# A change to a kernel

A Trainium2 kernel in raw Bass. Each change is traced through the code before it is run; then its result is given, and at the end why.

## The inputs

The reference program's inputs, by name, type and shape:

~~~text
x: float32 [4, 256, 256]
ctx_512: float32 [4, 256, 64]
L0_xattn_W0: float32 [8, 64, 32]
L0_xattn_a_self0: float32 [8, 32]
L0_xattn_a_neigh0: float32 [8, 32]
L0_xattn_b0: float32 [8, 32]
L0_xattn_W1: float32 [8, 256, 32]
L0_xattn_a_self1: float32 [8, 32]
L0_xattn_a_neigh1: float32 [8, 32]
L0_xattn_b1: float32 [8, 32]
L0_ffn_gate_w: float32 [16, 256]
L0_ffn_w_gate: float32 [16, 256, 176]
L0_ffn_w_up: float32 [16, 256, 176]
L0_ffn_w_down: float32 [16, 176, 256]
L0_ffn_sw_gate: float32 [256, 352]
L0_ffn_sw_up: float32 [256, 352]
L0_ffn_sw_down: float32 [352, 256]
L1_xattn_Wq: float32 [2048, 256]
L1_xattn_w_kc_q: float32 [16, 128, 192]
L1_xattn_w_kc_kv: float32 [16, 128, 64]
L1_xattn_W_qr: float32 [16, 192, 64]
L1_xattn_W_kr: float32 [16, 64, 64]
L1_xattn_Wo: float32 [256, 2048]
L1_ffn_w13: float32 [1408, 256]
L1_ffn_w2: float32 [256, 704]
L1_ffn_norm_w: float32 [704]
~~~

## The kernel

This version passes the check below. Parts that the changes do not touch are left out, as marked.

~~~python
from contextlib import ExitStack
import numpy as np
import concourse.bass as bass
from concourse import mybir
F32 = mybir.dt.float32
F16 = mybir.dt.float16
BF16 = mybir.dt.bfloat16
U32 = mybir.dt.uint32
ALU = mybir.AluOpType
ACT = mybir.ActivationFunctionType
AX_X = mybir.AxisListType.X
P = 128
B, S, D = 4, 256, 256
T = B * S
NT = T // P
TB = S // P
KT = D // P
CD = 64
GH, GO = 8, 32
E, TOPK, IE, CAP = 16, 4, 176, 128
IS = 352
AH, AK, AQ, AR = 16, 128, 192, 64
HID = 704
LN_EPS, RMS_EPS = 1e-5, 1e-5
MASK = 1e10
BIG = 3.0e38
ROUND = 1.5 * 2.0 ** 23
# ... lines 28 to 44 stand in the diff
def build(nc, a, out):
    ctx = ExitStack()
    with ctx:
        def sb(name, shape, dt=F32):
            return ctx.enter_context(nc.sbuf_tensor(name, shape, dt))
        def sem(name):
            return ctx.enter_context(nc.semaphore(name))
        bank = [ctx.enter_context(nc.psum_tensor(f"bank{i}", [P, 512], F32)) for i in range(8)]
        X = sb("X", [P, NT, D])
        ident = sb("ident", [P, P])
        identh = sb("identh", [P, P], BF16)
        half = sb("half", [P, 2])
        xlnT = sb("xlnT", [P, KT, T])
        bnst = sb("bnst", [P, TB, 6])
        mv = sb("mv", [P, TB, 2])
        veps = sb("veps", [P, TB])
        rstd = sb("rstd", [P, TB])
        xln = sb("xln", [P, TB, D])
        Nw = sb("Nw", [P, KT, AH * CD])
        Pw = sb("Pw", [P, AH // 2, D])
        work = sb("work", [P, 19200])
        place = [0]
        def at(shape, rows=P, dt=F32):
            n = int(np.prod(shape)) * (1 if dt is F32 else 0.5)
            lo = place[0]
            place[0] += int(n)
            assert place[0] <= 19200, place[0]
            x = work[0:rows, lo:place[0]]
            x = x if dt is F32 else x.bitcast(dt)
            names = "abcd"[:len(shape)]
            return x.rearrange(f"p ({' '.join(names)}) -> p {' '.join(names)}", **dict(zip(names[1:], shape[1:])))
        ctxT = at([T], CD)
        w0 = at([1, D], CD)
        w1 = at([KT, D])
        w0T = at([KT, CD])
        w1T = at([KT, D])
        cols = sb("cols", [P, 2, 3, KT])
        blockmask = sb("blockmask", [P, KT, GH])
        pickrow = sb("pickrow", [P, 8])
        place32, place16, place3 = sb("place32", [P, 2, 16]), sb("place16", [P, 16]), sb("place3", [P, 3])
        abd = at([2, KT, P])
        wrow = [at([1, P], CD), at([KT, P])]
        hi = at([S], dt=BF16)
        left = at([S])
        mid = at([S], dt=BF16)
        parts = at([S], dt=BF16)
        selfs = at([2, 2, S], dt=BF16)
# ... lines 92 to 105 stand in the diff
        gwT = sb("gwT", [P, KT, E])
        Lp = sb("Lp", [P, NT, E + TOPK])
        top8 = sb("top8", [P, NT, 8])
        rep = sb("rep", [P, NT, E + TOPK])
        sel = sb("sel", [P, NT, E])
        selb = sb("selb", [P, NT, E], BF16)
        prob = sb("prob", [P, NT, E])
        wgt = sb("wgt", [P, NT, E])
        ssum = sb("ssum", [P, NT])
        srec = sb("srec", [P, NT])
        keep = sb("keep", [P, NT, E])
        slotf = sb("slotf", [P, NT, E])
        slotv = sb("slotv", [P, NT, E], F16)
        key = sb("key", [P, NT, E])
        rowof = sb("rowof", [P, E])
        keytop = sb("keytop", [P, NT, 8])
        idx = sb("idx", [P, NT, TOPK], U32)
        eq = sb("eq", [P, NT, TOPK, E])
        wk = sb("wk", [P, NT, TOPK])
        upper = sb("upper", [P, P], BF16)
        upperf = sb("upperf", [P, P])
# ... lines 127 to 139 left out
        xgT = at([KT, E * CAP])
        kblk = xgT[:, 0, :].rearrange("p (b h s) -> p b h s", b=B, h=2)
        zrow = sb("zrow", [1, D])
        sgs = at([512])
        smid = at([3, 512])
# ... lines 145 to 150 left out
        wg = at([NW, KT, IE])
        wu = at([NW, KT, IE])
        wd = at([NW, 2, D], IH)
# ... lines 154 to 169 left out
        before = place[0]
        disp = at([NT, E, CAP], dt=F16)
        place[0] = before
        w13p = at([3, KT, 2 * HID], dt=BF16)
        w2p = at([3, 6, D], dt=BF16)
        swg = at([KT, IS])
        swu = at([KT, IS])
# ... lines 177 to 231 left out
        bias_ready = sem("bias_ready")
# ... lines 233 to 254 left out
        folded = sem("folded")
        e_mm = sem("e_mm")
        masked = sem("masked")
        d_ready = sem("d_ready")
        dT_done = sem("dT_done")
        e_done = sem("e_done")
        agg_mm = sem("agg_mm")
        agg_evac = sem("agg_evac")
        back_mm = sem("back_mm")
        y_ready = sem("y_ready")
# ... lines 265 to 267 left out
        veps_ready = sem("veps_ready")
        rstd_ready = sem("rstd_ready")
# ... lines 270 to 360 left out
        def _(sp):
# ... lines 362 to 368 left out
            sp.dma_start(ident[:, :], a["ident"]).then_inc(ld_ident, 16)
# ... lines 370 to 422 left out
            with sp.Fori(0, B) as b:
                for t in range(TB):
                    sp.wait_ge(f_out, b * TB + (t + 1) + 1)
                    sp.dma_start(out[bass.ds(b * S + t * P, P), :], yt[:, t, :]).then_inc(st_out[t], 16)
# ... lines 427 to 432 left out
        def _(pe):
# ... lines 434 to 445 left out
            def bias_rows():
                pe.wait_ge(ld_ident, 16)
                for l in range(2):
                    for k in range(KT):
                        c = (l * KT + k) * P
                        mm = pe.matmul(bank[7][:, c:c + P], cols[:, l, 2, k:k + 1].to_broadcast([P, P]), ident[:, :],
                                       start=True, stop=True)
                mm.then_inc(bias_mm, 1)
            def mix_turn(what):
                pe.wait_ge(mix_evac, MIX[what] - 1)
            def features_of(k):
                l, g = k // B, k % B
                return [ctxT[:, g * S:(g + 1) * S]] if l == 0 else [hT[:, g, 0, :], hT[:, g, 1, :]]
# ... lines 459 to 467 left out
            def rows(k):
                l, ft = k // B, features_of(k)
                pe.wait_ge(mix_evac, MIX["weights", 0]) if l else pe.wait_ge(wa_ready, 1)
                if l == 0:
                    pe.wait_ge(ld_ctxT, 16)
                else:
                    pe.wait_ge(mix_evac, MIX["hidden", k - B])
                mix_turn(("rows", k))
                for i in range(l + 1):
                    mm = pe.matmul(bank[5][:, 0:S], wrow[l][:, i, :], ft[i], start=i == 0, stop=i == l)
                mm.then_inc(mix_mm, 1)
            def feat(k):
                l, ft = k // B, features_of(k)
                mix_turn(("feat", k))
                if l == 0:
                    pe.wait_ge(ld_w0, 16)
                    pe.wait_ge(ld_ctxT, 16)
                for t in range(TB):
                    for i in range(l + 1):
                        mm = pe.matmul(bank[5][:, t * D:(t + 1) * D], ft[i][:, t * P:(t + 1) * P],
                                       (w1 if l else w0)[:, i, :], start=i == 0, stop=i == l)
                mm.then_inc(mix_mm, 1)
            def pair_sum(i, t, again):
                k, h = i // GH, i % GH
# ... lines 492 to 503 stand in the diff
                    mm.then_inc(e_mm if again else x_mm, 1)
            def score_transposes(i):
                pe.wait_ge(ld_ident, 16)
                pe.wait_ge(d_ready, 2 * i + 2)
                if i >= 2:
                    pe.wait_ge(e_done, i - 1)
# ... lines 510 to 523 stand in the diff
                                  featS[:, k % 2, m, (4 * c + j) * GO:(4 * c + j + 1) * GO],
                                  ET[:, q % 2, j, m * S:(m + 1) * S], start=m == 0, stop=m == 1,
                                  tile_position=(0, 32 * j))
            def exp_sums(q):
                pe.wait_ge(big_ready, 2)
                for m in range(TB):
                    for j in range(4):
                        mm = pe.matmul(bank[4][32 * j:32 * j + 32, S:2 * S], ones32[:, :],
                                       ET[:, q % 2, j, m * S:(m + 1) * S], start=m == 0, stop=m == 1,
                                       tile_position=(0, 32 * j))
# ... lines 534 to 544 stand in the diff
                pe.wait_ge(h_ready, k + 1)
                mix_turn(("hidden", k))
                for f in range(KT):
                    for t in range(TB):
                        c = f * S + t * P
                        mm = pe.transpose(bank[5][:, c:c + P], Ee[:, k % 2, t, f * P:(f + 1) * P], ident[:, :])
                mm.then_inc(mix_mm, 1)
            def ln_transposes(g):
                pe.wait_ge(xln_ready, 2 * g + 2)
                mix_turn(("normed", g))
                for k in range(KT):
                    for t in range(TB):
                        c = k * S + t * P
                        mm = pe.transpose(bank[5][:, c:c + P], xln[:, t, k * P:(k + 1) * P], ident[:, :])
                mm.then_inc(mix_mm, 1)
# ... lines 560 to 579 stand in the diff
                    elif what == "weights":
                        second_weights()
                    elif what == "feat":
                        feat(k)
                    elif what == "hidden":
                        hidden_transposes(k)
                    else:
                        ln_transposes(k)
            pe.wait_ge(mix_evac, len(MIX))
            pe.wait_ge(ld_ffn0, 16 * 3)
            for c in range(2):
                for k in range(KT):
                    mm = pe.matmul(bank[6 + c][0:E, :], gwT[:, k, :], xlnT[:, k, c * 512:(c + 1) * 512],
                                   start=k == 0, stop=k == 1)
                mm.then_inc(logitT_mm, 1)
            for t in range(NT):
                pe.wait_ge(logitT_evac, t // 4 + 1)
                mm = pe.transpose(bank[5][:, t * E:(t + 1) * E], lgT[:, t * P:(t + 1) * P], ident[0:E, 0:E])
            mm.then_inc(logit_mm, 1)
            pe.wait_ge(ld_attn, 16 * 6)
            for j in range(AJ):
# ... lines 601 to 612 left out
            for q in range(4):
                pe.wait_ge(cT_evac, q + 1)
                for j in (2 * q, 2 * q + 1):
                    for t in range(2):
                        c = (j % 2 * 2 + t) * P
                        mm = pe.transpose(bank[(4, 5, 0, 1)[q]][0:96, c:c + P], cT[:, j, t * 96:(t + 1) * 96],
                                          ident[:, :])
# ... lines 620 to 630 left out
            for q in range(2):
                pe.wait_ge(dT_evac, q + 1)
                for j in range(4 * q, 4 * q + 4):
                    mm = pe.transpose(bank[4 + q][:, j % 4 * P:(j % 4 + 1) * P], dT[:, j, :], ident[:, :])
# ... lines 635 to 651 left out
            for q in range(4):
                pe.wait_ge(nT_evac, q + 1)
                for j in (2 * q, 2 * q + 1):
                    for t in range(2):
                        c = (j % 2 * 2 + t) * P
                        mm = pe.transpose(bank[q][:, c:c + P], nT[:, j, t * P:(t + 1) * P], ident[:, :])
# ... lines 658 to 695 left out
            def att_ln_transposes(b):
                pe.wait_ge(l2_xln, b * 2 + 2)
                pe.wait_ge(q_evac, b * 8 + 1)
                for k in range(KT):
                    for t in range(TB):
                        c = k * S + t * P
                        mm = pe.transpose(bank[6][:, c:c + P], xln[:, t, k * P:(k + 1) * P], ident[:, :])
                mm.then_inc(l2_T_mm, 1)
            def att_queries(b, j, first=False):
# ... lines 705 to 708 left out
                for k in range(KT):
                    mm = pe.matmul(bank[6 + j % 2][:, 0:S], Nw[:, k, j * P:(j + 1) * P], xT3[:, k, :],
                                   start=k == 0, stop=k == 1)
                mm.then_inc(q_mm, 1)
            def att_back_transposes(b, j):
                pe.wait_ge(en2_ready, b * 32 + (4 * j + 4) + 1)
                for h in range(2):
# ... lines 716 to 719 left out
                    for t in range(TB):
                        for m in range(TB):
                            c = m * S + t * P
                            mm = pe.transpose(bank[2 + h][:, c:c + P], E2[:, j % 2, t, h, m * P:(m + 1) * P],
                                              ident[:, :])
# ... lines 725 to 734 left out
            def att_context(b, j):
# ... lines 736 to 739 left out
                for h in range(2):
                    for m in range(TB):
                        mm = pe.matmul(bank[4 + j % 2][h * CD:(h + 1) * CD, 0:S], kvb[:, m, :],
# ... lines 743 to 753 left out
            def kv_transposes(b):
                pe.wait_ge(kvT_ready, 2 * b)
                for t in range(TB):
                    mm = pe.transpose(bank[6][:, t * P:(t + 1) * P],
                                      kvr[:, b * TB + t, :, :].rearrange("p a c -> p (a c)"), ident[:, :])
# ... lines 759 to 881 left out
        def _(act):
            act.sem_inc(exo_ready, 1)
            act.sem_inc(q_evac, 1)
            act.sem_inc(ex2_ready, 1)
            act.sem_inc(et2_act, 1)
            act.sem_inc(f_q2, 1)
            act.sem_inc(f_q2T, 1)
            act.dma_start(w0T[:, :, :], a["w0T"].rearrange("(k p) n -> p k n", p=P)).then_inc(ld_wrow, 16)
            act.dma_start(cols[:, :, :, :], a["cols"].rearrange("p (l i k) -> p l i k", l=2, i=3)).then_inc(ld_wrow, 16)
            act.dma_start(blockmask[:, :, :], a["block"].rearrange("(k p) h -> p k h", p=P)).then_inc(ld_wrow, 16)
            act.dma_start(w1T[:, :, :], a["w1T"].rearrange("(k p) n -> p k n", p=P)).then_inc(ld_w1, 16)
            act.dma_start(w1[:, :, :], a["w1"].rearrange("(k p) n -> p k n", p=P)).then_inc(ld_w1, 16)
            def mix_taken(what, dst, src):
                act.wait_ge(mix_mm, MIX[what])
                act.activation(dst, src, ACT.Copy).then_inc(mix_evac, 1)
            def hi_part(k):
                act.wait_ge(mix_mm, MIX["rows", k])
                if k > 0:
                    act.wait_ge(left_ready, k)
                act.activation(hi[:, :], bank[5][:, 0:S], ACT.Copy).then_inc(hi_ready, 1)
            def feat_copy(k):
                if k >= 2:
                    act.wait_ge(agg_mm, 2 * (k - 1))
# ... lines 905 to 911 stand in the diff
                if q >= 2:
                    act.wait_ge(agg_mm, q - 1)
                act.activation(ET[:, q % 2, i % 4, :], bank[2 + i % 2][:, :], ACT.Exp).then_inc(e_done, 1)
            def agg_copy(q):
                act.wait_ge(agg_mm, q + 1)
                if q >= 2:
                    act.wait_ge(back_mm, q - 1)
                act.activation(aggS[:, q % 2, :], bank[4][:, :], ACT.Copy).then_inc(agg_evac, 1)
            def elu_exp(k):
                act.wait_ge(y_ready, 2 * k + 2)
                if k >= 2:
                    act.wait_ge(h_ready, k - 1)
                if 2 <= k < B + 2:
                    act.wait_ge(mix_mm, MIX["hidden", k - 2])
                if k >= B + 2:
                    act.wait_ge(x1_ready, k - 2 - B + 1)
                act.activation(Ee[:, k % 2, :, :], Y[:, k % 2, :, :], ACT.Exp).then_inc(y_exp, 1)
            act.wait_ge(wa_mm, 1)
# ... lines 930 to 945 stand in the diff
                    elif what == "weights":
                        mix_taken((what, k), wrow[1][:, :, :].rearrange("p f c -> p (f c)"), bank[5][:, 0:KT * P])
                    elif what == "hidden":
                        mix_taken((what, k), hT[:, k, :, :].rearrange("p f s -> p (f s)"), bank[5][:, :])
# ... lines 950 to 958 stand in the diff
            act.wait_ge(route_exp_in, 1)
            act.activation(prob[:, :, :], prob[:, :, :], ACT.Exp).then_inc(route_exp, 1)
            for q in range(4):
                act.wait_ge(cT_mm, q + 1)
                act.activation(cT[:, 2 * q:2 * q + 2, :].rearrange("p j q -> p (j q)"), bank[q][:, 0:2 * AQ],
                               ACT.Copy).then_inc(cT_evac, 1)
            for q in range(4):
                act.wait_ge(c_mm, q + 1)
                act.activation(cQ[:, 2 * q:2 * q + 2, :, :].rearrange("p j t c -> p (j t c)"),
                               bank[(4, 5, 0, 1)[q]][0:96, :], ACT.Copy).then_inc(c_evac, 1)
            for q in range(2):
                act.wait_ge(dT_mm, q + 1)
                act.activation(dT[:, 4 * q:4 * q + 4, :].rearrange("p j k -> p (j k)"), bank[2 + q][:, :],
                               ACT.Copy).then_inc(dT_evac, 1)
            for q in range(2):
                act.wait_ge(d_mm, q + 1)
                act.activation(dK[:, 4 * q:4 * q + 4, :].rearrange("p j c -> p (j c)"), bank[4 + q][:, :],
                               ACT.Copy).then_inc(d_evac, 1)
            for q in range(4):
                act.wait_ge(nT_mm, q + 1)
                act.activation(nT[:, 2 * q:2 * q + 2, :].rearrange("p j d -> p (j d)"), bank[q][:, :],
# ... lines 980 to 1014 left out
            def att_query_evac(b, j, first=False):
# ... lines 1016 to 1018 left out
                act.activation(qT[:, j, :], bank[6 + j % 2][:, 0:S], ACT.Copy).then_inc(q_evac, 1)
# ... lines 1020 to 1024 left out
            def att_exp(b, j, first=False):
# ... lines 1026 to 1028 left out
                for t in range(TB):
                    act.wait_ge(mx_ready, b * 16 + (2 * j + t + 1))
                    for h in range(2):
                        act.activation(E2[:, j % 2, t, h, :], bank[t][:, h * S:(h + 1) * S], ACT.Exp,
# ... lines 1033 to 1040 left out
            def ff_relu(n, g, first=False):
# ... lines 1042 to 1045 left out
                for lo, w, bk in ((0, 512, 0), (512, HID - 512, 2)):
                    act.activation(r1[:, lo:lo + w], bank[3 * g + bk][:, 0:w], ACT.Relu,
                                   scale=is1[:, g:g + 1]).then_inc(f_relu, 1)
# ... lines 1049 to 1063 left out
            for c in range(2):
                for i in range(3):
# ... lines 1066 to 1069 left out
                    if n < B:
                        act.wait_ge(kvT_mm, n + 1)
                        for h in range(2):
                            act.activation(kblk[h * CD:(h + 1) * CD, n, h, :], bank[6][h * CD:(h + 1) * CD, 0:S],
# ... lines 1074 to 1128 left out
        def _(dve):
# ... lines 1130 to 1147 left out
            def layernorm_stats(b, base, veps_sem, keep_at=None):
# ... lines 1149 to 1154 left out
                dve.tensor_scalar(var, stats[:, :, 1], LN_EPS, None, ALU.add).then_inc(veps_sem, 1)
# ... lines 1156 to 1173 left out
            def row_places():
                dve.wait_ge(ld_ident, 16)
                link(dve.tensor_reduce(place32[:, :, :], ident[:, :].rearrange("p (a o r) -> p o r a", a=4, o=2),
                                       AX_X, ALU.add))
                parts_of = place32[:, :, 0:6].rearrange("p o (g j) -> p o g j", g=2)
                link(dve.tensor_reduce(pickrow[:, 2:6].rearrange("p (o g) -> p o g", o=2), parts_of, AX_X, ALU.add))
                link(dve.tensor_tensor(pickrow[:, 6:8], pickrow[:, 2:4], pickrow[:, 4:6], ALU.add))
                link(dve.tensor_tensor(place16[:, :], place32[:, 0, :], place32[:, 1, :], ALU.add))
                link(dve.tensor_reduce(place3[:, :], place16[:, 0:6].rearrange("p (g j) -> p j g", g=2), AX_X, ALU.add,
                                       negate=True))
                link(dve.tensor_tensor(pickrow[:, 0:1], place3[:, 1:2], place3[:, 2:3], ALU.add))
            def row_weights(l):
                for k in range(KT):
                    spots = abd[:, l, k, :].rearrange("p (m d r) -> p m d r", m=4, d=2)
                    heads = blockmask[:, k, :].rearrange("p (d m) -> p m d", d=2).unsqueeze(3).to_broadcast([P, 4, 2, 3])
                    for i in range(2):
                        dve.tensor_scalar(spots[:, :, :, 3 * i:3 * i + 3], heads, cols[:, l, i, k:k + 1], -1.0, ALU.mult,
                                          ALU.mult).then_inc(abd_ready, 1)
            def split_rows(k):
                dve.wait_ge(hi_ready, k + 1)
                if k > 0:
                    dve.wait_ge(outer_ready, 3 * k)
                dve.scalar_tensor_tensor(left[:, :], hi[:, :], pickrow[:, 0:1], bank[5][:, 0:S], ALU.mult, ALU.add,
                                         ).then_inc(left_ready, 1)
                dve.wait_ge(left_ready, k + 1)
                dve.sem_inc(mix_evac, 1)
                link(dve.tensor_copy(mid[:, :], left[:, :]))
                dve.scalar_tensor_tensor(parts[:, :], mid[:, :], place3[:, 2:3], left[:, :], ALU.mult, ALU.add,
                                         ).then_inc(parts_ready, 1)
            def adjacency(g):
                layernorm_apply(g, 0, rstd_ready, g + 1, maskN[:, g, :, :])
                link(dve.tensor_scalar(maskN[:, g, :, :], maskN[:, g, :, :], 1.0, MASK, ALU.subtract, ALU.mult))
# ... lines 1206 to 1225 stand in the diff
                dve.tensor_tensor(Y[:, k % 2, :, c * P:(c + 1) * P].rearrange("p t (h o) -> p t h o", h=4),
                                  both[:, :, 0:P].rearrange("p t (h o) -> p t h o", h=4),
                                  Ri[:, :, :].unsqueeze(3).to_broadcast([P, TB, 4, GO]), ALU.mult).then_inc(y_ready, 1)
            def last_elu(k):
                g = k - B
                dve.wait_ge(y_exp, k + 1)
                link(dve.tensor_scalar(Ee[:, k % 2, :, :], Ee[:, k % 2, :, :], 1.0, 1.0, ALU.min, ALU.subtract))
                dve.scalar_tensor_tensor(Ee[:, k % 2, :, :], Y[:, k % 2, :, :], 0.0, Ee[:, k % 2, :, :], ALU.max,
                                         ALU.add).then_inc(h_ready, 1)
                dve.wait_ge(h_ready, k + 1)
                xb = X[:, g * TB:(g + 1) * TB, :]
                dve.tensor_tensor(xb, xb, Ee[:, k % 2, :, :], ALU.add).then_inc(x1_ready, 1)
            def keep_rows(g):
                xh = xhi[:, g * TB:(g + 1) * TB, :]
                dve.wait_ge(xln_ready, 2 * g + 2)
                link(dve.tensor_copy(xh, xln[:, :, :]))
                link(dve.tensor_tensor(xlo[:, g * TB:(g + 1) * TB, :], xln[:, :, :], xh, ALU.subtract))
            dve.memset(abd[:, :, :, :], 0.0).then_inc(abd_zero, 1)
            row_places()
            dve.engine_nop().then_inc(pick_ready, 1)
            dve.wait_ge(abd_zero, 1)
            dve.wait_ge(ld_wrow, 16 * 3)
            row_weights(0)
            dve.wait_ge(ld_x[0], 16)
            layernorm_stats(0, 0, veps_ready)
            split_rows(0)
            adjacency(0)
            row_weights(1)
            dve.wait_ge(bias_mm, 1)
            dve.tensor_copy(biasb[:, :, :].rearrange("p l d -> p (l d)"), bank[7][:, :]).then_inc(bias_ready, 1)
            dve.wait_ge(ld_const, 16 * 3)
            dve.wait_ge(ld_ident, 16)
# ... lines 1258 to 1289 stand in the diff
            base = steps[0]
            steps[0] = 0
            dve.wait_ge(big_ready, 6)
            dve.wait_ge(logit_mm, 1)
            link(dve.tensor_copy(Lp[:, :, 0:E], bank[5][:, 0:NT * E].rearrange("p (t e) -> p t e", t=NT)), base)
            for t in range(NT):
                link(dve.max(top8[:, t, :], Lp[:, t, :]), base)
            dve.tensor_tensor(prob[:, :, :], Lp[:, :, 0:E], top8[:, :, 4:5].to_broadcast([P, NT, E]),
                              ALU.subtract).then_inc(route_exp_in, 1)
            for t in range(NT):
                link(dve.match_replace(rep[:, t, :], top8[:, t, :], Lp[:, t, :], -BIG), base)
            link(dve.tensor_scalar(sel[:, :, :], rep[:, :, 0:E], -BIG, None, ALU.is_equal), base)
            dve.tensor_copy(selb[:, :, :], sel[:, :, :]).then_inc(sel_ready, 1)
            dve.wait_ge(route_exp, 1)
            link(dve.tensor_reduce(ssum[:, :], prob[:, :, :], AX_X, ALU.add), base)
            link(dve.reciprocal(srec[:, :], ssum[:, :]), base)
            link(dve.tensor_tensor(prob[:, :, :], prob[:, :, :], srec[:, :].unsqueeze(2).to_broadcast([P, NT, E]),
                                   ALU.mult), base)
            link(dve.tensor_tensor(wgt[:, :, :], prob[:, :, :], sel[:, :, :], ALU.mult), base)
            link(dve.tensor_reduce(ssum[:, :], wgt[:, :, :], AX_X, ALU.add), base)
            link(dve.tensor_scalar(ssum[:, :], ssum[:, :], 1e-20, None, ALU.add), base)
# ... lines 1311 to 1317 left out
            link(dve.tensor_scalar(slotv[:, :, :], slotf[:, :, :], NO_SLOT, None, ALU.add), base)
# ... lines 1319 to 1329 left out
            dve.tensor_scalar(idx[:, :, :], keytop[:, :, 0:TOPK], -1.0, float(ZROW), ALU.mult,
                              ALU.add).then_inc(idx_ready, 1)
# ... lines 1332 to 1336 left out
            link(dve.tensor_reduce(wk[:, :, :], eq[:, :, :, :], AX_X, ALU.add), base)
# ... lines 1338 to 1345 left out
            def combine(t):
                dve.wait_ge(g_ld[t], 16 * TOPK)
                for k in range(TOPK):
                    link(dve.scalar_tensor_tensor(X[:, t, :], gath[:, t * TOPK + k, :], wk[:, t, k:k + 1],
                                                  X[:, t, :], ALU.mult, ALU.add), base)
# ... lines 1351 to 1355 left out
            def split_w2(k):
                rows = min(P, HID - k * P)
                x = w2f[0:rows, k, :]
                for part in range(3):
                    y = w2p[0:rows, part, k, :]
# ... lines 1361 to 1367 left out
            for c in range(2):
                for i in range(3):
                    rows = min(P, IS - i * P)
                    dve.wait_ge(shs_ready, n + 1)
                    dve.wait_ge(shd_mm, c * 4)
                    dve.tensor_tensor(smid[0:rows, i, :], sgs[0:rows, :], bank[2 + n % 2][0:rows, :],
# ... lines 1374 to 1380 left out
                for t in range(4):
                    dve.wait_ge(shd_mm, c * 4 + t + 1)
                    dve.tensor_tensor(X[:, c * 4 + t, :], X[:, c * 4 + t, :], bank[4 + t % 2][:, 0:D],
                                      ALU.add).then_inc(shd_add, 1)
# ... lines 1385 to 1406 left out
            def att_context_evac(b, j):
                dve.wait_ge(cx_mm, b * 8 + (j + 1) + 1)
                dve.wait_ge(o_mm, b + 1)
                dve.tensor_copy(cxT[:, j, :], bank[4 + j % 2][:, 0:S]).then_inc(cx_evac, 1)
# ... lines 1411 to 1415 left out
            def att_add(b):
                dve.wait_ge(o_mm, b + 1 + 1)
                xb = X[:, bass.ds(b * TB, TB), :].rearrange("p t d -> p (t d)")
                dve.tensor_tensor(xb, xb, bank[7][:, :], ALU.add).then_inc(x3_ready, 1)
            def to_integers(tmp, x, scale, base):
                link(dve.tensor_scalar(tmp, x, scale, ROUND, ALU.mult, ALU.add), base)
# ... lines 1422 to 1443 left out
            def ff_mean(n):
                dve.wait_ge(f_sq_ready, n + 1)
                dve.tensor_scalar(msq[:, :], ms[:, :], 1.0 / HID, RMS_EPS, ALU.mult, ALU.add,
# ... lines 1447 to 1458 left out
            def ff_result(n, b, t):
                dve.wait_ge(f_o_mm, n + 1 + 1)
                dve.wait_ge(st_out[t], b * 16 + 16)
                dve.scalar_tensor_tensor(yt[:, t, :], bank[7][:, 0:D], is2[:, t:t + 1], row(b, t), ALU.mult,
                                         ALU.add).then_inc(f_out, 1)
# ... lines 1464 to 1551 left out
        def _(pool):
            pool.sem_inc(en2_ready, 1)
            pool.wait_ge(consts_ready, 1)
            def root(count, veps_sem, rstd_sem, src=None, dst=None):
                pool.wait_ge(veps_sem, count)
                src = veps[:, :] if src is None else src
                dst = rstd[:, :] if dst is None else dst
                pool.tensor_tensor(dst, src, half[:, 0:src.shape[1]], ALU.pow).then_inc(rstd_sem, 1)
            def outer_rows(k):
                pool.wait_ge(pick_ready, 1)
                pool.wait_ge(parts_ready, k + 1)
                if k >= 2:
                    pool.wait_ge(e_mm, GH * (k - 1))
                for odd in range(2):
                    pool.tensor_scalar(selfs[:, k % 2, odd, :], parts[:, :], pickrow[:, 2 + 2 * odd:3 + 2 * odd],
                                       pickrow[:, 3 + 2 * odd:4 + 2 * odd], ALU.mult, ALU.add).then_inc(outer_ready, 1)
                pool.tensor_scalar(neighs[:, k % 2, :], parts[:, :], pickrow[:, 7:8], pickrow[:, 6:7], ALU.mult,
                                   ALU.add).then_inc(outer_ready, 1)
            def feat_bias(k):
                pool.wait_ge(bias_ready, 1)
                pool.wait_ge(mix_evac, MIX["feat", k])
                f = featS[:, k % 2, :, :]
                pool.tensor_tensor(f, f, biasb[:, k // B, :].unsqueeze(1).to_broadcast([P, TB, D]), ALU.add,
                                   ).then_inc(feat_ready, 1)
            def elu(k):
                pool.wait_ge(y_exp, k + 1)
                e, y = Ee[:, k % 2, :, :], Y[:, k % 2, :, :]
                pool.tensor_scalar(e, e, 1.0, 1.0, ALU.min, ALU.subtract).then_inc(elu_step, 1)
                pool.tensor_scalar(y, y, 0.0, None, ALU.max).then_inc(elu_step, 1)
                pool.wait_ge(elu_step, 2 * k + 2)
                pool.tensor_tensor(e, e, y, ALU.add).then_inc(h_ready, 1)
                if k >= B:
                    pool.wait_ge(h_ready, k + 1)
                    xb = X[:, (k - B) * TB:(k - B + 1) * TB, :]
                    pool.tensor_tensor(xb, xb, e, ALU.add).then_inc(x1_ready, 1)
# ... lines 1587 to 1605 stand in the diff
            for b in range(B):
                k4 = kv[:, b * TB:(b + 1) * TB, :]
                d4 = kvr[:, b * TB:(b + 1) * TB, 0, :]
                t4 = kvt[:, b * TB:(b + 1) * TB, :]
                H2 = CD // 2
                pool.tensor_tensor(d4, k4, cosd[:, :, :], ALU.mult).then_inc(pool_step, 1)
                pool.tensor_tensor(t4[:, :, 0:H2], k4[:, :, H2:CD], sind[:, :, 0:H2], ALU.mult,
                                   ).then_inc(pool_step, 1)
                pool.tensor_tensor(t4[:, :, H2:CD], k4[:, :, 0:H2], sind[:, :, H2:CD], ALU.mult,
                                   ).then_inc(pool_step, 1)
                pool.wait_ge(pool_step, 5 * b + 3)
                pool.tensor_tensor(d4[:, :, 0:H2], d4[:, :, 0:H2], t4[:, :, 0:H2], ALU.subtract,
                                   ).then_inc(pool_step, 1)
                pool.tensor_tensor(d4[:, :, H2:CD], d4[:, :, H2:CD], t4[:, :, H2:CD], ALU.add,
                                   ).then_inc(pool_step, 1)
            pool.wait_ge(pool_step, 5 * B)
            pool.tensor_copy(kvr[:, :, 1, :], kvr[:, :, 0, :]).then_inc(kvr_ready, 1)
            pool.wait_ge(ld_w13, 16 * 4)
            pool.wait_ge(disp_mm, 8)
            for part in range(3):
                y = w13p[:, part, :, :]
# ... lines 1627 to 1635 left out
            for t in range(NT):
                if t == 6:
                    root(1, l2_veps, l2_rstd)
# ... lines 1639 to 1653 left out
            with pool.Fori(0, B - 1) as b:
                root(b + 2, l2_veps, l2_rstd)
# ... lines 1656 to 1659 left out
            def ff_root(b):
                root(b + 1, f_veps, f_rstd, fveps[:, b, :], fstat[:, b, 4:6])
            def ff_weigh(n, first=False):
# ... lines 1663 to 1670 left out
                root(n + 1, f_ms, f_rms, msq[:, :], rms[:, :])
# ... lines 1672 to 1683 left out
def _layouts(inp):
    f = lambda n: np.asarray(inp[n])
    rows = lambda n: f(n).reshape(T, -1)
    pos = np.arange(S, dtype=np.float32)
    inv = (np.float32(1.0) / np.float32(10000.0) ** (np.arange(0, CD, 2, dtype=np.float32) / np.float32(CD)))
    freqs = pos[:, None] * inv.astype(np.float32)[None, :]
    block = np.zeros((2 * P, GH), np.float32)
    for h in range(GH):
        block[h * GO:(h + 1) * GO, h] = -1.0
    pick = np.zeros((96 + GH, GH), np.float32)
    for r in (0, 64, 96):
        pick[r:r + GH] = np.eye(GH, dtype=np.float32)
    return {
        "x": rows("x"),
        "ctx": rows("ctx_512"),
        "ctxT": rows("ctx_512").T,
# ... lines 1700 to 1715 left out
        "ident": np.eye(P, dtype=np.float32),
# ... lines 1717 to 1723 left out
def kernel(**inputs):
# ... lines 1725 to 1735 left out
    return r.results[0]["out_0"].reshape(B, S, D)
~~~

## The check

Each version is built for the chip and then run in the instruction-level simulator with its race detector on. The run must end, and the outputs must be finite and agree with the reference within bounds. A version can fail by a data race, a semaphore race, a deadlock, NaN or inf, wrong values, a read of memory that it has not written, or a refusal by the build. The simulator fills memory that was never written with NaN and refuses most reads of bytes that still belong to an earlier tile.

## Change 1, to the kernel above

~~~diff
--- before.py
+++ after.py
@@ -28,17 +28,18 @@
 NO_SLOT = 200.0
 ZROW = E * CAP
 HEADS = 2 * B * GH
-TAIL = 24
-XB = (0, 1, 6)
+PAIRS = HEADS // 2
+TAIL = 14
+XB = (0, 1, 6, 7)
 def mix_order():
     at = {0: [("rows", 1)], 1: [("weights", 0)]}
     for k in range(1, 2 * B):
         if k > 1:
-            at.setdefault(GH * k - 10, []).append(("rows", k))
-        at.setdefault(GH * k - 4, []).append(("feat", k))
+            at.setdefault(4 * k - 4, []).append(("rows", k))
+        at.setdefault(4 * k - 2, []).append(("feat", k))
     for k in range(B):
-        at.setdefault(GH * k + 18, []).append(("hidden", k))
-        at.setdefault(GH * (k + B) + 22, []).append(("normed", k))
+        at.setdefault(4 * k + 11, []).append(("hidden", k))
+        at.setdefault(4 * (k + B) + 12, []).append(("normed", k))
     names = [("rows", 0), ("feat", 0)] + [w for s in sorted(at) for w in at[s]]
     return at, {w: n + 1 for n, w in enumerate(names)}
 MIX_AT, MIX = mix_order()
@@ -92,14 +93,14 @@
         neighs = at([2, S], dt=BF16)
         featS = at([2, TB, D])
         biasb = at([2, D])
-        L = at([2, TB, S])
+        L = at([4, TB, S])
         ET = at([2, 4, KT * S])
         aggS = at([2, 2 * S])
         Y = at([2, TB, D])
         Ee = at([2, TB, D])
         hT = at([B, KT, S])
         maskN = Nw[:, :, :].rearrange("p a (c t s) -> p (a c) t s", c=2, t=TB)
-        M = sb("M", [P, 2, TB])
+        M = sb("M", [P, 4, TB])
         Ri = sb("Ri", [P, TB, 4])
         ones32 = sb("ones32", [P, GO])
         place[0] = 0
@@ -492,12 +493,14 @@
                 j = h % 4
                 if t == 0 and not again:
                     pe.wait_ge(outer_ready, 3 * (k + 1))
-                    if i >= 3:
-                        pe.wait_ge(masked, 2 * (i - 2))
+                    if i >= 4:
+                        pe.wait_ge(masked, 2 * (i - 3))
+                    if 2 <= i < 4:
+                        pe.wait_ge(bias_ready, 1)
                 if t == 0 and again:
                     pe.wait_ge(folded, i + 1)
                 r = slice(32 * j, 32 * j + 32)
-                mm = pe.matmul(bank[XB[i % 3]][:, t * S:(t + 1) * S], selfs[r, k % 2, h // 4, t * P:(t + 1) * P],
+                mm = pe.matmul(bank[XB[i % 4]][:, t * S:(t + 1) * S], selfs[r, k % 2, h // 4, t * P:(t + 1) * P],
                                neighs[r, k % 2, :], start=t == 0 and not again, stop=True, tile_position=(32 * j, 0),
                                skip_group_check=True)
                 if t == 1:
@@ -510,14 +513,14 @@
                 for t in range(TB):
                     for m in range(TB):
                         c = m * S + t * P
-                        mm = pe.transpose(bank[2 + i % 2][:, c:c + P], L[:, i % 2, t, m * P:(m + 1) * P], ident[:, :])
+                        mm = pe.transpose(bank[2 + i % 2][:, c:c + P], L[:, i % 4, t, m * P:(m + 1) * P], ident[:, :])
                 mm.then_inc(dT_done, 1)
             def aggregate(q):
                 k, c = q // 2, q % 2
                 pe.wait_ge(e_done, 4 * q + 4)
                 pe.wait_ge(feat_ready, k + 1)
                 if q > 0:
-                    pe.wait_ge(agg_evac, q)
+                    pe.wait_ge(y_ready, q)
                 for m in range(TB):
                     for j in range(4):
                         pe.matmul(bank[4][32 * j:32 * j + 32, 0:S],
@@ -534,11 +537,10 @@
                 mm.then_inc(agg_mm, 1)
             def to_rows(q):
                 pe.wait_ge(agg_evac, q + 1)
-                pe.wait_ge(y_ready, q) if q > 0 else pe.wait_ge(bias_ready, 1)
                 for t in range(TB):
                     for i in range(2):
                         c = t * S + i * P
-                        mm = pe.transpose(bank[7][:, c:c + P], aggS[:, q % 2, i * S + t * P:i * S + (t + 1) * P],
+                        mm = pe.transpose(bank[4][:, c:c + P], aggS[:, q % 2, i * S + t * P:i * S + (t + 1) * P],
                                           ident[:, :])
                 mm.then_inc(back_mm, 1)
             def hidden_transposes(k):
@@ -560,20 +562,22 @@
             rows(0)
             feat(0)
             bias_rows()
-            for s in range(-2, HEADS + TAIL):
-                if 1 <= s <= HEADS:
-                    score_transposes(s - 1)
-                for t in range(TB):
-                    if 0 <= s + 1 < HEADS:
-                        pair_sum(s + 1, t, True)
-                    if s + 2 < HEADS:
-                        pair_sum(s + 2, t, False)
-                if s % 4 == 1 and 5 <= s < HEADS + 5:
-                    aggregate((s - 5) // 4)
-                if s % 4 == 2 and 6 <= s < HEADS + 6:
-                    exp_sums((s - 6) // 4)
-                if s % 4 == 0 and 8 <= s < HEADS + 8:
-                    to_rows((s - 8) // 4)
+            for s in range(-1, PAIRS + TAIL):
+                for t in range(TB):
+                    for i in (2 * s, 2 * s + 1):
+                        if 0 <= i < HEADS:
+                            pair_sum(i, t, True)
+                    for i in (2 * s + 2, 2 * s + 3):
+                        if i < HEADS:
+                            pair_sum(i, t, False)
+                if 2 <= s < PAIRS + 2:
+                    score_transposes(2 * s - 4)
+                    score_transposes(2 * s - 3)
+                if s % 2 == 0 and 4 <= s < PAIRS + 4:
+                    aggregate((s - 4) // 2)
+                    exp_sums((s - 4) // 2)
+                if s % 2 == 1 and 5 <= s < PAIRS + 5:
+                    to_rows((s - 5) // 2)
                 for what, k in MIX_AT.get(s, ()):
                     if what == "rows":
                         rows(k)
@@ -905,7 +909,7 @@
                 mix_taken(("feat", k), featS[:, k % 2, :, :].rearrange("p t d -> p (t d)"), bank[5][:, :])
             def fold(i):
                 act.wait_ge(x_mm, i + 1)
-                act.activation(bank[XB[i % 3]][:, :], bank[XB[i % 3]][:, :], ACT.Relu, scale=-0.8).then_inc(folded, 1)
+                act.activation(bank[XB[i % 4]][:, :], bank[XB[i % 4]][:, :], ACT.Relu, scale=-0.8).then_inc(folded, 1)
             def exponentials(i):
                 q = i // 4
                 act.wait_ge(dT_done, i + 1)
@@ -930,16 +934,21 @@
             act.activation(wrow[0][:, 0, :], bank[0][0:CD, 0:P], ACT.Copy).then_inc(wa_ready, 1)
             hi_part(0)
             feat_copy(0)
-            for s in range(-2, HEADS + TAIL):
-                if 1 <= s <= HEADS:
-                    exponentials(s - 1)
-                if s + 2 < HEADS:
-                    fold(s + 2)
-                if s % 4 == 3 and 7 <= s < HEADS + 7:
-                    agg_copy((s - 7) // 4)
-                k, h = divmod(s - 14, GH)
+            for s in range(-1, PAIRS + TAIL):
+                for i in (2 * s + 2, 2 * s + 3):
+                    if i < HEADS:
+                        fold(i)
+                if s % 2 == 1 and 5 <= s < PAIRS + 5:
+                    agg_copy((s - 5) // 2)
+                if 2 <= s < PAIRS + 2:
+                    exponentials(2 * s - 4)
+                    exponentials(2 * s - 3)
+                k, h = divmod(s - 8, GH // 2)
                 if h == 0 and 0 <= k < 2 * B:
                     elu_exp(k)
+                for what, k in MIX_AT.get(s - 1, ()):
+                    if what == "feat":
+                        feat_copy(k)
                 for what, k in MIX_AT.get(s, ()):
                     if what == "rows":
                         hi_part(k)
@@ -950,9 +959,6 @@
                     elif what == "normed":
                         mix_taken((what, k), xlnT[:, :, k * S:(k + 1) * S],
                                   bank[5][:, :].rearrange("p (k s) -> p k s", k=KT))
-                for what, k in MIX_AT.get(s - 1, ()):
-                    if what == "feat":
-                        feat_copy(k)
             for c in range(2):
                 act.wait_ge(logitT_mm, c + 1)
                 act.activation(lgT[:, c * 512:(c + 1) * 512], bank[6 + c][0:E, :], ACT.Copy).then_inc(logitT_evac, 1)
@@ -1206,20 +1212,20 @@
             def mask_and_shift(i):
                 g = i // GH % B
                 dve.wait_ge(e_mm, i + 1)
-                if i >= 2:
-                    dve.wait_ge(dT_done, i - 1)
-                for t in range(TB):
-                    dve.tensor_tensor_reduce(L[:, i % 2, t, :], bank[XB[i % 3]][:, t * S:(t + 1) * S],
-                                             maskN[:, g, t, :], 1.0, -3.4e38, ALU.add, ALU.max, M[:, i % 2, t:t + 1],
+                if i >= 4:
+                    dve.wait_ge(dT_done, i - 3)
+                for t in range(TB):
+                    dve.tensor_tensor_reduce(L[:, i % 4, t, :], bank[XB[i % 4]][:, t * S:(t + 1) * S],
+                                             maskN[:, g, t, :], 1.0, -3.4e38, ALU.add, ALU.max, M[:, i % 4, t:t + 1],
                                              ).then_inc(masked, 1)
                 for t in range(TB):
                     dve.wait_ge(masked, 2 * i + t + 1)
-                    dve.tensor_scalar(L[:, i % 2, t, :], L[:, i % 2, t, :], M[:, i % 2, t:t + 1], None,
+                    dve.tensor_scalar(L[:, i % 4, t, :], L[:, i % 4, t, :], M[:, i % 4, t:t + 1], None,
                                       ALU.subtract).then_inc(d_ready, 1)
             def normalise_rows(q):
                 k, c = q // 2, q % 2
                 dve.wait_ge(back_mm, q + 1)
-                both = bank[7][:, :].rearrange("p (t w) -> p t w", t=TB)
+                both = bank[4][:, :].rearrange("p (t w) -> p t w", t=TB)
                 link(dve.reciprocal(Ri[:, :, :], both[:, :, P:2 * P:GO]))
                 if k >= 2:
                     dve.wait_ge(h_ready, k - 1)
@@ -1258,32 +1264,33 @@
             dve.tensor_copy(identh[:, :], ident[:, :]).then_inc(big_ready, 1)
             dve.tensor_copy(upper[:, :], upperf[:, :]).then_inc(big_ready, 1)
             dve.tensor_copy(iotah[:, :], iotaf[:, :]).then_inc(big_ready, 1)
-            for s in range(HEADS + TAIL):
-                if s < HEADS:
-                    mask_and_shift(s)
-                if s % 4 == 1 and 9 <= s < HEADS + 9:
-                    normalise_rows((s - 9) // 4)
+            for s in range(PAIRS + TAIL):
+                if s < PAIRS:
+                    mask_and_shift(2 * s)
+                    mask_and_shift(2 * s + 1)
+                if s % 2 == 1 and 5 <= s < PAIRS + 5:
+                    normalise_rows((s - 5) // 2)
                 for what, k in MIX_AT.get(s - 1, ()):
                     if what == "rows":
                         split_rows(k)
-                g = (s + 5) // GH
-                if s % GH == 3 and g < B:
+                g = (s + 3) // (GH // 2)
+                if s % (GH // 2) == 1 and g < B:
                     dve.wait_ge(ld_x[g], 16)
                     layernorm_stats(g, 0, veps_ready)
-                if s % GH == 4 and (s + 4) // GH < B:
-                    adjacency((s + 4) // GH)
-                if s == HEADS + 7:
+                if s % (GH // 2) == 2 and (s + 2) // (GH // 2) < B:
+                    adjacency((s + 2) // (GH // 2))
+                if s == PAIRS + 4:
                     last_elu(2 * B - 1)
-                k, h = divmod(s - 19, GH)
+                k, h = divmod(s - 10, GH // 2)
                 if h == 0 and B <= k < 2 * B:
                     dve.wait_ge(x1_ready, k - B + 1)
                     layernorm_stats(k - B, 0, veps_ready)
-                k, h = divmod(s - 20, GH)
+                k, h = divmod(s - 11, GH // 2)
                 if h == 0 and B <= k < 2 * B:
                     if k > B:
                         dve.wait_ge(mix_mm, MIX["normed", k - B - 1])
                     layernorm_apply(k - B, 0, rstd_ready, B + k - B + 1, xln, xln_ready)
-                k, h = divmod(s - 22, GH)
+                k, h = divmod(s - 12, GH // 2)
                 if h == 0 and B <= k < 2 * B:
                     keep_rows(k - B)
             dve.wait_ge(mix_mm, len(MIX))
@@ -1587,19 +1594,19 @@
             root(1, veps_ready, rstd_ready)
             outer_rows(0)
             feat_bias(0)
-            for s in range(HEADS + TAIL):
+            for s in range(PAIRS + TAIL):
                 for what, k in MIX_AT.get(s - 1, ()):
                     if what == "rows":
                         outer_rows(k)
-                if s % GH == 3 and (s + 5) // GH < B:
-                    root((s + 5) // GH + 1, veps_ready, rstd_ready)
-                for what, k in MIX_AT.get(s - 2, ()):
+                if s % (GH // 2) == 1 and (s + 3) // (GH // 2) < B:
+                    root((s + 3) // (GH // 2) + 1, veps_ready, rstd_ready)
+                for what, k in MIX_AT.get(s - 1, ()):
                     if what == "feat":
                         feat_bias(k)
-                k, h = divmod(s - 15, GH)
+                k, h = divmod(s - 8, GH // 2)
                 if h == 0 and 0 <= k < 2 * B - 1:
                     elu(k)
-                k, h = divmod(s - 19, GH)
+                k, h = divmod(s - 10, GH // 2)
                 if h == 0 and B <= k < 2 * B:
                     root(k + 1, veps_ready, rstd_ready)
             pool.wait_ge(ld_kv, 16 * 3)
~~~

### Trace

1. Hunks in order.
 - Constants: `PAIRS` 32, `TAIL` 14, `XB = (0, 1, 6, 7)`, new `mix_order` steps.
 - `L` and `M` go from 2 to 4 slots.
 - `pair_sum`: 4 banks, `masked` wait from i>=4, `bias_ready` wait for i=2,3.
 - `score_transposes` reads `L[:, i % 4]`; `aggregate` waits `y_ready` q in place of `agg_evac` q.
 - `to_rows` writes bank 4 and loses its `y_ready`/`bias_ready` wait.
 - PE, ACT, DVE and Pool loops run by pairs. On ACT, `feat_copy` moves ahead of the `MIX_AT.get(s)` work.
 - `fold`, `mask_and_shift` and `normalise_rows` use the new banks and slots.

2. Space. Words in the first layout: ctxT 1024, w0 256, w1 512, w0T 128, w1T 512, abd 512, wrow 384, hi 128, left 256, mid 128, parts 128, selfs 512, neighs 256, featS 1024, biasb 512, L 2048, ET 4096, aggS 1024, Y 1024, Ee 1024, hT 2048. The sum is 17536, under 19200. `M` grows 16 bytes per partition. ET through hT move up 1024 words. The loads that later fill `work` are in left-out lines, so their ordering against the moved tiles cannot be read.

3. Is a score bank rewritten too early? First pass of i waits `masked, 2 * (i - 3)`. For i=4 that is 2, both reads of i=0 from bank 0. For i=63 it is 120, both reads of i=59 from bank 7. At step s the four live indices 2s..2s+3 fall in four different banks. Closed.

4. Written bits. At s=0 PE issues again(0), again(1), first(2), first(3) for t=0, then all for t=1. First pass t=0 has `start=True`, which clears the bank's bits; t=1 has start False and overwrites; the second pass adds onto what `fold` left, since ScalarE does not alter the bits (the Trainium skill, PSUM). Can two row tiles meet in one bank? Indices i and i+4 share h%4, so bank XB[i%4] always takes row tile 32*(i%4). The skill's warning about different row tiles in one bank is not met.

5. Bank 7 at the start. `bias_rows` writes it and DVE copies it, then increments `bias_ready`. pair_sum(3) is first issued at s=0, and its wait `bias_ready, 1` stands ahead. Does that wait cycle? DVE increments it before its loop and needs only `bias_mm`, issued before the PE loop, and preamble work. Bank 0's first use follows `wa_ready`, waited in `rows(0)`. Closed.

6. Bank 4 now holds sums and their transposes. Chain for q: aggregate and exp_sums at PE step 2q+4, `agg_mm`; ACT copies at 2q+5, `agg_evac`; `to_rows` waits `agg_evac, q + 1` and overwrites bank 4; DVE waits `back_mm, q + 1`, reads twice and increments `y_ready` on the second; aggregate(q+1) waits `y_ready, q + 1`. The first read is linked before. Each reader is finished before the next writer. The removed `agg_evac, q` wait survives in PE's own to_rows(q-1). `aggS` reuse keeps `back_mm, q - 1`. Start flags: exp_sums clears bits over the bank, after aggregate's groups have ended; data stays. Closed.

7. L slots. mask(i) waits `dT_done, i - 3`: for i=4 it is 1, transposes of i=0. At DVE step 2 (i=4) PE step 2 issues transposes 0 and 1, after pair sums 4..7. Those first passes need `masked` up to 8 for i=7, from mask(3) at DVE step 1. No cycle. Generally PE step s needs DVE masks through 2s-1, and DVE step s needs transposes 2s-4 and 2s-3 from PE step s. Closed.

8. Exponentials at ACT step s need PE transposes of step s, which wait e_done 2s-5 and 2s-4, both from ACT step s-1. ACT puts `fold` first (PE step s), then agg_copy((s-5)//2), whose matmuls are PE step s-1. aggregate(q) needs e_done 4q+4, from ACT step 2q+3. ET reuse for q needs agg_mm q-1, from PE step 2q, while exp(4q) is at 2q+2. Closed.

9. Mix order: rows1@0, weights@1, feat1@2, rows2@4, feat2@6, rows3@8, feat3@10, hidden0@11, rows4@12, feat4@14, hidden1@15 … hidden3@23, rows7@24, feat7@26, normed@28,32,36,40. ACT copies feat k at 4k-1, ahead of hidden at the same step: at 11 it takes feat3, then hidden0, matching `MIX`. Keeping the old order would have cycled; the moved block avoids it. rows4 needs hidden0 (11 before 12); rows7 needs hidden3 (23 before 24). weights@1 needs DVE's split_rows(1) at step 1, preceded only by mask(2), mask(3), which need PE step 1 pair sums issued ahead of weights. Closed.

10. featS: feat_copy(k) waits `agg_mm, 2 * (k - 1)`, last at PE step 4k-2, ahead of feat(k) there. feat_bias(k) runs at Pool step 4k-1 and aggregate(2k) at 4k+4. selfs: outer_rows(k) at Pool 4k-3 waits e_mm 8(k-1), reached at PE 4k-5; first(8k) is at PE 4k-1. Closed.

11. Elu path: normalise(2k+1) at DVE 4k+7, elu_exp and elu at 4k+8, hidden at 4k+11. normalise(2k) at 4k+5 waits h_ready k-1, from Pool 4k. Does `last_elu(7)` at DVE 36 race Pool's increments of `h_ready`? DVE first waits `x1_ready, 3` at step 34 for k=6, which follows Pool's elu(6) from step 32. Ordered. y_exp 8 comes from ACT step 36 after normalise(15) at 35.

12. Layer norm: stats for g at DVE 1,5,9 with Pool root at 1,5,9 and adjacency at 2,6,10; mask(8g) starts at DVE 4g. Second layer: stats 26,30,34,38, root the same steps, apply 27,31,35,39, normed 28..40, keep_rows 28..40. Loops end at 45, so nothing falls off: last transposes 33, aggregate(15) 34, to_rows and normalise 35.

13. After the loop, logit matmuls write banks 6 and 7. PE already waited `d_ready` 128 for i=63, so DVE's reads of both are over. Bank 4's last reader feeds y_ready, elu, x1, xln and the final `mix_evac` wait. Closed.

14. Weighing: no fault is found in printed lines. The riskiest new access is `to_rows` overwriting bank 4, closed by `pe.wait_ge(agg_evac, q + 1)` and aggregate's `y_ready, q`. What remains is the shifted `work` layout against unseen loads. The forecast is a pass.

Verdict before the run: it passes the check (chance of passing: 86 in 100).

### Result

The version passed the check. It also gave the right result on a Trainium2 chip.

## Why change 1 passed

A near version deadlocked:

~~~text
DeadlockException: Deadlock detected!
simulate(): machine quiescent with 14 timeline(s) still parked — deadlock:
  Core 0: PE waits for ACT, ACT waits for PE.
  The program has branches, so an instruction said to be still to come may never run.
  Core 0: PE is stuck at I-359 (Matmult, kernel.py:478): mix_evac (Sem134) is 4 and must be >= 5. ACT I-3229 (Activation, kernel.py:900) would add 1, but comes 2 instructions after I-3226, where ACT is stuck; 20 more instructions would add to it.
[cut]
~~~

From that version to this one:

~~~diff
--- before.py
+++ after.py
@@ -36,8 +36,8 @@
     for k in range(1, 2 * B):
         if k > 1:
-            at.setdefault(4 * k - 5, []).append(("rows", k))
+            at.setdefault(4 * k - 4, []).append(("rows", k))
         at.setdefault(4 * k - 2, []).append(("feat", k))
     for k in range(B):
-        at.setdefault(4 * k + 10, []).append(("hidden", k))
+        at.setdefault(4 * k + 11, []).append(("hidden", k))
         at.setdefault(4 * (k + B) + 12, []).append(("normed", k))
     names = [("rows", 0), ("feat", 0)] + [w for s in sorted(at) for w in at[s]]
@@ -947,4 +947,7 @@
                 if h == 0 and 0 <= k < 2 * B:
                     elu_exp(k)
+                for what, k in MIX_AT.get(s - 1, ()):
+                    if what == "feat":
+                        feat_copy(k)
                 for what, k in MIX_AT.get(s, ()):
                     if what == "rows":
@@ -957,7 +960,4 @@
                         mix_taken((what, k), xlnT[:, :, k * S:(k + 1) * S],
                                   bank[5][:, :].rearrange("p (k s) -> p k s", k=KT))
-                for what, k in MIX_AT.get(s - 1, ()):
-                    if what == "feat":
-                        feat_copy(k)
             for c in range(2):
                 act.wait_ge(logitT_mm, c + 1)
~~~

The tight place is the order of turns on bank 5. PE takes them in `MIX` order, and ACT must serve them in the same order.

In the near version `("rows", 2)` stood at step 4·2−5 = 3. `feat_copy(1)` also fell in ACT step 3, but after the `MIX_AT.get(s)` work. ACT therefore reached `hi_part(2)`, which waits for `mix_mm` 6. PE's `rows(2)` had to pass `pe.wait_ge(mix_evac, MIX[what] - 1)`, that is 5. Only `feat_copy(1)` gives the fifth count, and it came later on ACT. The message says exactly "mix_evac (Sem134) is 4 and must be >= 5", with the ACT increment behind the place where ACT is stuck. The stuck ACT instruction is likely `hi_part(2)`, since the message does not name its wait.

Now `at.setdefault(4 * k - 4, [])` puts rows 2 at step 4, one step after `feat_copy(1)`. Hidden 0 moves from step 10, shared with feat 3, to step 11. There `feat_copy(3)` also falls, and the moved `for what, k in MIX_AT.get(s - 1, ())` block runs it first. The old block order with hidden at 11, or hidden at 10 in either block order, would cycle in the same way, with `mix_evac` short of 9 (inferred from the code). The rule is from the code.

The trace in hindsight. The forecast was right. Step 9 decided it: it laid out the mix steps, saw `feat_copy` at 4k−1 meet hidden at step 11, and named the moved block. It did not test the tighter rows placement, which the near version's message shows. Recounted and agreeing: 17536 words, `masked` 120 for i=63, `e_mm` reached at PE 4k−5, `last_elu` at 36, and loops ending at 45. Step 2 left the moved `work` layout against left-out loads open, and step 5 leaned on partly unprinted preamble; the simulator pass and the correct chip result show no failure in either.

To carry over. When a software-pipelined schedule is regrouped and engines share one bank by numbered turns, list each engine's issue order step by step, including ties within a step and work run one step late, and compare it with the turn numbers.
